# A change to a kernel

A Trainium2 kernel in raw Bass. Each change is traced through the code before it is run; then its result is given, and at the end why.

## The inputs

From the reference program:

~~~python
kernel_name = 'mk_macaron_d1_jaxref_r4_18c11b'
_drawn_inputs = setup_inputs
def setup_inputs(seed: int=0):
    np.random.seed(seed)
    _w = jnp.asarray
    def _L0_attn_setup():
        import jax, jax.numpy as jnp
        import numpy as np
        import math
        E, N, K, R = (256, 16, 4, 64)
        B, L = (2, 512)
        key = jax.random.key(seed)
        ks = jax.random.split(key, 8)
        gn = lambda k, sh, sc: jax.random.normal(k, sh, dtype=jnp.float32) * sc
        W_z = gn(ks[0], (E, E), E ** (-0.5))
        W_params = gn(ks[1], (R + 2 * N, E), E ** (-0.5))
        conv_w = gn(ks[2], (E, 1, K), 0.5)
        dt_std = R ** (-0.5) * 0.1
        W_dt = jax.random.uniform(ks[3], (E, R), jnp.float32, -dt_std, dt_std)
        b_dt = jnp.full((E,), math.log(math.expm1(0.001)), dtype=jnp.float32)
        A_log = jnp.tile(jnp.log(jnp.arange(1, N + 1, dtype=jnp.float32))[None, :], (E, 1))
        D = jnp.ones((E,), dtype=jnp.float32)
        W_out = gn(ks[4], (E, E), E ** (-0.5))
        x = jax.random.normal(ks[5], (B, L, E), dtype=jnp.float32)
        return dict(x=x, W_z=W_z, W_params=W_params, conv_w=conv_w, W_dt=W_dt, b_dt=b_dt, A_log=A_log, D=D, W_out=W_out)
    _L0_attn_in = _L0_attn_setup()
    def _L0_ffn_setup():
        import jax, jax.numpy as jnp
        import numpy as np
        DIM = 256
        HIDDEN = 768
        SCALE = 1.0 / 127.0
        def _dequant(w_int, dtype):
            return w_int.astype(dtype) * jnp.asarray(SCALE, dtype)
        key = jax.random.key(seed)
        k_x, k_g, k_u, k_d = jax.random.split(key, 4)
        x = jax.random.normal(k_x, (4, 512, DIM), dtype=jnp.float32)
        w_gate = jax.random.randint(k_g, (HIDDEN, DIM), -127, 128, dtype=jnp.int32)
        w_up = jax.random.randint(k_u, (HIDDEN, DIM), -127, 128, dtype=jnp.int32)
        w_down = jax.random.randint(k_d, (DIM, HIDDEN), -127, 128, dtype=jnp.int32)
        return {'x': x, 'w_gate': w_gate, 'w_up': w_up, 'w_down': w_down}
    _L0_ffn_in = _L0_ffn_setup()
    _d = {'L0_attn_x': _L0_attn_in['x'], 'L0_attn_W_z': _L0_attn_in['W_z'], 'L0_attn_W_params': _L0_attn_in['W_params'], 'L0_attn_conv_w': _L0_attn_in['conv_w'], 'L0_attn_W_dt': _L0_attn_in['W_dt'], 'L0_attn_b_dt': _L0_attn_in['b_dt'], 'L0_attn_A_log': _L0_attn_in['A_log'], 'L0_attn_D': _L0_attn_in['D'], 'L0_attn_W_out': _L0_attn_in['W_out'], 'L0_ffn_w_gate': _L0_ffn_in['w_gate'], 'L0_ffn_w_up': _L0_ffn_in['w_up'], 'L0_ffn_w_down': _L0_ffn_in['w_down']}
    _x0 = _d['L0_attn_x']
    _d['L0_attn_x'] = jax.random.normal(jax.random.fold_in(jax.random.key(seed), 1), (16, 1024, 256), dtype=_x0.dtype)
    del _x0
    return _d
def setup_inputs(seed=0):
    import zlib
    import numpy as np
    out = dict(_drawn_inputs(seed))
    spreads = {'L0_attn_b_dt': (-6.907255172729492, 0.6), 'L0_attn_D': (1.0, 0.6)}
    factors = {'L0_attn_W_z': 8.0,
     'L0_attn_W_params': 8.0,
     'L0_attn_conv_w': 8.0,
     'L0_attn_W_dt': 8.0,
     'L0_attn_A_log': 8.0,
     'L0_attn_W_out': 8.0}
    for name, (base, spread) in spreads.items():
        noise = np.random.default_rng([zlib.crc32(name.encode()), seed]).standard_normal(out[name].shape)
        drawn = base * np.exp(spread * noise) if base else spread * noise
        out[name] = jnp.asarray(drawn.astype(out[name].dtype))
    for name, factor in factors.items():
        out[name] = (out[name] * factor).astype(out[name].dtype)
    return out
~~~

## The kernel

This version passes the check below. Parts that the changes do not touch are left out, as marked.

~~~python
from contextlib import ExitStack
import numpy as np
import concourse.bass as bass
from concourse import mybir
ALU = mybir.AluOpType
ACT = mybir.ActivationFunctionType
AX_X = mybir.AxisListType.X
F32 = mybir.dt.float32
F32R = mybir.dt.float32r
F16 = mybir.dt.float16
I32 = mybir.dt.int32
P = 128
B, L, E = 16, 1024, 256
HID = 768
N, KW, R = 16, 4, 64
EH = E // P
CH = 512
NC = L // CH
TJ = CH // P
HM = HID // P
AHEAD, DECAYS = 2, 4
HIDS = 3
TANHS = 4
BANKS = 6
EPS = 1e-5
A_MIN = 1e-5
XS = 1024.0
Q = 127.0
GATE_HALF = 0.5 / (XS * Q)
H_SCALE = 0.25 / (XS * Q) ** 2
OUT_SCALE = 1.0 / Q
C_ROW, CD_ROW = 64, 96
PROWS = CD_ROW + N
LOOP_FROM, LOOP_TO = 2, 14
def steps(b):
    ssm, ffn1, ffn2, ln1 = 0 <= b < B, 0 <= b + 1 < B, 0 <= b - 1 < B, 1 <= b + 2 < B
    at = {q: [] for q in range(2 * N + 4)}
    def put(q, *ev):
        at[q].append(ev)
    def rows(q, lag, f, bt, c):
        put(q, "ln", f, bt, c)
        put(q, "lr", f, bt, c)
        put(q + lag, "lx", f, bt, c)
    def turned(q, f, bt, c):
        put(q, "T", f, bt, c)
        put(q, "Te", f, bt, c)
        if f != 2:
            put(q + 1, "Tl", f, bt, c)
    def hidden(f, bt, q0):
        for c in range(NC):
            for m in range(HM):
                q = q0 + c * (HM + 1) + m
                put(q, "gu", f, bt, c, m)
                put(q, "th", "gu", f, bt, c, m)
                put(q + 1, "sh", f, bt, c, m)
                put(q + 2, "hi", f, bt, c, m)
                put(q + 2, "lo", f, bt, c, m)
    def down(f, bt, c, q):
        for jp in range(2):
            put(q, "dn", f, bt, c, jp)
            put(q + 1, "rs", f, bt, c, jp)
    out = []
    if b == -1:
        for c in range(NC):
            out += [("ld", 0, c)] + [(k, 1, 0, c) for k in ("ln", "lr", "lx", "T", "Te", "Tl")]
    if ffn2:
        put(2, "gate", b - 1)
        for jp in range(2 * NC):
            put(3, "op", b - 1, jp)
            put(4, "ra", b - 1, jp)
        down(2, b - 1, 0, 22)
        down(2, b - 1, 1, 29)
        rows(6, 1, 3, b - 1, 0)
        turned(9, 3, b - 1, 0)
        rows(12, 1, 3, b - 1, 1)
        turned(15, 3, b - 1, 1)
    if ffn1:
        down(1, b + 1, 0, 8)
        down(1, b + 1, 1, 15)
        rows(10, 1, 2, b + 1, 0)
        turned(12, 2, b + 1, 0)
        rows(16, 1, 2, b + 1, 1)
        turned(18, 2, b + 1, 1)
        for c in range(NC):
            put(19, "pm", b + 1, c)
            put(20, "pe", b + 1, c)
        put(21, "pl", b + 1)
        for c in range(NC):
            for h in range(EH):
                put(20 + c, "cv", b + 1, h, c)
                put(20 + c, "th", "cv", b + 1, h, c)
                put(21 + c, "us", b + 1, h, c)
        put(23, "u0", b + 1)
        for h in range(EH):
            for kind, q in (("dt", 22), ("da", 22), ("dl", 23), ("dp", 24), ("df", 25)):
                for c in range(NC):
                    put(q + 2 * h, kind, b + 1, h, c)
        put(28, "dt0", b + 1)
        for h in range(EH):
            for c in range(NC):
                put(25 + h, "rm", b + 1, h, c)
                put(26 + h, "ai", b + 1, h, c)
    if ln1:
        for c in range(NC):
            put(17, "ld", b + 2, c)
        rows(21, 1, 1, b + 2, 0)
        turned(24, 1, b + 2, 0)
        rows(27, 1, 1, b + 2, 1)
        turned(30, 1, b + 2, 1)
    if ssm:
        for c in range(NC):
            for h in range(EH):
                put(4 + c, "z", b, h, c)
                put(4 + c, "th", "z", b, h, c)
                put(5 + c, "zs", b, h, c)
    if ffn1:
        hidden(1, b + 1, 0)
    if ffn2:
        hidden(2, b - 1, 14)
    for q in range(2 * N + 4):
        row, slot = (b, q + AHEAD) if q + AHEAD < 2 * N else (b + 1, q + AHEAD - 2 * N)
        if q < 2 * N and 0 <= row < B:
            out.append(("ex", row, slot // EH, slot % EH))
        if ssm and q < 2 * N:
            out.append(("scan", b, q // EH, q % EH))
        out += at[q]
        if ssm and q < 2 * N:
            if q:
                out.append(("cm", b, (q - 1) // EH, (q - 1) % EH))
            if q % EH == 0:
                out.append(("bc", b, q // EH))
        if ssm and q == 2 * N - 1:
            out.append(("cm", b, N - 1, EH - 1))
    if ffn1:
        for h in range(EH):
            out.append(("d", b + 1, h))
    if ffn2:
        for c in range(NC):
            out.append(("st", b - 1, c))
    return out
class Counts:
    def __init__(self):
        self.at, self.bank, self.prev, self.total, self.was = {}, {}, {}, {}, {}
        last = {}
        self.slope = {}
        count, jobs, order = {}, 0, {}
        for b in range(-1, B + 1):
            for ev in steps(b):
                kind = ev[0]
                if kind == "T" and ev[1] != 2:
                    self.was[ev] = last.get(("gu", ev[3]))
                elif kind == "hi":
                    self.was[ev] = last.get("dn")
                elif kind == "lx":
                    self.was[ev] = last.get("T")
                if kind in ("lx", "T"):
                    assert last.get("row", "T") != kind, "rows are normalised and transposed in turns"
                    last["row"] = kind
                if kind == "gu":
                    last["gu", ev[3]] = ev + ("up",)
                elif kind == "dn":
                    last["dn"] = ev
                elif kind == "T":
                    last["T"] = ev + (EH - 1,)
                for job in self.jobs(ev):
                    k = jobs % BANKS
                    self.bank[job] = k
                    self.at["ready", job] = self.at["free", job] = (k, jobs // BANKS + 1)
                    jobs += 1
                for sem, n in self.increments(ev):
                    for i in range(n):
                        count[sem] = count.get(sem, 0) + 1
                    self.at[sem, ev] = (sem, count[sem])
                    before = order.setdefault(sem, [])
                    self.prev[sem, ev] = list(before[-TANHS:])
                    before.append(ev)
            self.total[b] = dict(count, jobs=jobs)
        one, two = self.total[LOOP_FROM - 1], self.total[LOOP_FROM + 1]
        self.slope = {s: two[s] - one[s] for s in two if s != "jobs"}
        assert (two["jobs"] - one["jobs"]) % BANKS == 0
        self.bank_slope = (two["jobs"] - one["jobs"]) // BANKS
    @staticmethod
    def jobs(ev):
        kind = ev[0]
        if kind == "gu":
            return [ev + ("gate",), ev + ("up",)]
        if kind == "T":
            return [ev + (h,) for h in range(EH)]
        return [ev] if kind in ("dn", "op", "z", "pm", "cv", "dt", "rm") else []
    @staticmethod
    def increments(ev):
        kind = ev[0]
        if kind == "ln":
            return [("stats", 1), ("meanvar", 1)]
        if kind == "Te":
            return [("xhi", EH)] if ev[1] != 2 else []
        if kind == "cm":
            return [("weighted", 1), ("summed", 1)]
        one = {"bc": "c_spread", "gate": "gated", "pe": "c_high", "u0": "u_first", "dt0": "dt_first", "ai": "acc_begun",
               "d": "du", "da": "sp_exp", "dl": "sp_ln", "dp": "sp_sum", "df": "sp_added", "th": "tanh", "hi": "hi",
               "lo": "lo", "lr": "rstd", "lx": "normed", "ex": "decay", "scan": "scanned"}
        if kind in one:
            return [(one[kind], {"gate": EH, "da": 2, "dp": 3, "lr": 4}.get(kind, 1))]
        if kind in ("ld", "st"):
            return [(f"{kind}{ev[2]}", 16)]
        return []
def macaron_kernel(nc, x, W_z, W_params, conv_w, W_dt, b_dt, A_log, D, W_out, w_gate, w_up, w_down, out):
    K = Counts()
    with ExitStack() as ctx:
        def sb(name, shape, dt=F32):
            return ctx.enter_context(nc.sbuf_tensor(name, shape, dt))
        def sem(name):
            return ctx.enter_context(nc.semaphore(name))
        x_in = sb("x_in", [P, NC * TJ, E])
        x_mid = [sb(f"x_mid{i}", [P, NC * TJ, E]) for i in range(2)]
        x_fin = sb("x_fin", [P, NC * TJ, E])
        normed = sb("normed", [P, TJ, E])
        stats = sb("stats", [P, 2, TJ, 6])
# ... lines 219 to 225 left out
        hid = sb("hid", [P, HIDS, CH])
        hid_hi = sb("hid_hi", [P, HM, CH], F16)
        hid_lo = sb("hid_lo", [P, HM, CH], F16)
        zs = sb("zs", [P, EH, L])
        u = [sb(f"u{i}", [P, EH, 2 + L]) for i in range(2)]
        du = sb("du", [P, EH, L])
        dt = [sb(f"dt{i}", [P, EH, 1 + L]) for i in range(2)]
        params = sb("params", [P, L])
        c_parts = [sb(f"c_parts{i}", [P, L], F32R) for i in range(2)]
# ... lines 235 to 241 left out
        wu_t = sb("wu_t", [P, EH, HID], F16)
        wd_t = sb("wd_t", [P, HM, E], F16)
        wz_t = sb("wz_t", [P, EH, E])
        wp_t = sb("wp_t", [P, EH, PROWS])
# ... lines 246 to 262 left out
        flat = ring[:].rearrange("p s n -> p (s n)")
        st_g = flat[:, 0:HM * E]
        st_u = flat[:, HM * E:2 * HM * E]
        st_d = flat[:, 2 * HM * E:3 * HM * E]
        o = 3 * HM * E
        st_z, st_o = flat[:, o:o + EH * E], flat[:, o + EH * E:o + 2 * EH * E]
        o += 2 * EH * E
        st_p, st_dt = flat[:, o:o + E], flat[:, o + E:o + E + EH * R]
        work = [ctx.enter_context(nc.psum_tensor(f"work{i}", [P, CH], F32)) for i in range(BANKS)]
        c_bank = ctx.enter_context(nc.psum_tensor("c_bank", [P, L], F32))
        ready = [sem(f"bank_ready{i}") for i in range(BANKS)]
        free = [sem(f"bank_free{i}") for i in range(BANKS)]
        S = {s: sem(s) for s in K.slope}
        w_landed, w_set, w_turned, w_kept = sem("w_landed"), sem("w_set"), sem("w_turned"), sem("w_kept")
        s_ident, s_exp, s_set, s_flag, s_fix = sem("s_ident"), sem("s_exp"), sem("s_set"), sem("s_flag"), sem("s_fix")
        def wait(eng, what, step, turn, less=0, apart=False):
            if (what, step) not in K.at:
                return
            s, n = K.at[what, step]
            n -= less
            if what in ("ready", "free"):
                s, slope = (ready if what == "ready" else free)[s], K.bank_slope
            else:
                s, slope = S[s], K.slope[s]
            if turn is not None:
                n = eng.to_reg(turn * slope + n) if apart else turn * slope + n
                if apart:
                    eng.wait_ge(s_set, 1)
            eng.wait_ge(s, n)
        def wait_before(eng, what, step, back, turn):
            before = K.prev[what, step]
            if len(before) >= back:
                wait(eng, what, before[-back], turn)
        def bank(job):
            return work[K.bank[job]]
        def done(job):
            return ready[K.bank[job]]
        def freed(job):
            return free[K.bank[job]]
        def parts(eng, part):
            for b in range(-1, LOOP_FROM):
                part(b, None)
            with eng.Fori(0, (LOOP_TO - LOOP_FROM) // 2) as turn:
                for b in (LOOP_FROM, LOOP_FROM + 1):
                    part(b, turn)
            for b in range(LOOP_TO, B + 1):
                part(b, None)
        def row(b, turn):
            return b if turn is None else turn * 2 + b
        weight_loads = 13
        groups = 8 + 3 + 1 + 1 + 1 + 1 + 1
        block = ctx.enter_context(nc.Block())
        @block.sync
        def _(sp):
            for dst, src in (
                (st_g.bitcast(I32).rearrange("p (m e) -> p m e", m=HM), w_gate.rearrange("(m p) e -> p m e", p=P)),
                (st_u.bitcast(I32).rearrange("p (m e) -> p m e", m=HM), w_up.rearrange("(m p) e -> p m e", p=P)),
                (st_d.bitcast(I32).rearrange("p (h k) -> p h k", h=EH), w_down.rearrange("(h p) k -> p h k", p=P)),
                (st_z.rearrange("p (h e) -> p h e", h=EH), W_z.rearrange("(h p) e -> p h e", p=P)),
# ... lines 322 to 331 left out
            def part(b, turn):
                for ev in steps(b):
                    if ev[0] == "ld":
                        _, bt, c = ev
                        wait(sp, "free", ("dn", 1, bt - 1, c, 1), turn)
                        src = x[row(bt, turn)].rearrange("(c j p) e -> c p j e", c=NC, p=P)[c]
                        sp.dma_start(x_in[:, c * TJ:(c + 1) * TJ, :], src).then_inc(S[f"ld{c}"], 16)
                    elif ev[0] == "st":
                        _, bt, c = ev
                        wait(sp, "free", ("dn", 2, bt, c, 1), turn)
                        dst = out[row(bt, turn)].rearrange("(c j p) e -> c p j e", c=NC, p=P)[c]
                        sp.dma_start(dst, x_fin[:, c * TJ:(c + 1) * TJ, :]).then_inc(S[f"st{c}"], 16)
            parts(sp, part)
            for c in range(NC):
                sp.wait_ge(S[f"st{c}"], 16 * B)
        @block.tensor
        def _(pe):
# ... lines 349 to 351 left out
            def turn_group(blocks):
                nonlocal n
                if n >= BANKS:
                    pe.wait_ge(w_kept, n - BANKS + 1)
                for i, src in enumerate(blocks):
                    k, m = src.shape
                    last = pe.transpose(work[n % BANKS][0:m, i * P:i * P + k], src, ident[0:k, 0:k])
                last.then_inc(w_turned, 1)
                n += 1
            for w in (st_g, st_u):
                for k in range(EH):
                    for m0 in (0, 4):
                        turn_group([w[:, m * E + k * P:m * E + (k + 1) * P] for m in range(m0, min(m0 + 4, HM))])
            for m0 in range(0, HM, 2):
                turn_group([st_d[:, h * HID + m * P:h * HID + (m + 1) * P] for m in (m0, m0 + 1) for h in range(EH)])
            for w in (st_z, st_o):
# ... lines 368 to 376 left out
            def part(b, turn):
                def take(job):
                    s, n = K.at["free", job]
                    if n > 1:
                        n -= 1
                        pe.wait_ge(free[s], n if turn is None else turn * K.bank_slope + n)
                    return bank(job)
                for ev in steps(b):
                    kind = ev[0]
                    if kind == "T":
                        wait(pe, "normed", ("lx",) + ev[1:], turn)
                        for h in range(EH):
                            job = ev + (h,)
# ... lines 390 to 392 left out
                            last.then_inc(done(job), 1)
                    elif kind == "gu":
                        _, f, bt, c, m = ev
                        wait(pe, "free", ("T", 1 if f == 1 else 3, bt, c, EH - 1), turn)
                        for w, name in ((wg_t, "gate"), (wu_t, "up")):
                            job = ev + (name,)
                            dst = take(job)
                            for k in range(EH):
                                for i, part_ in enumerate((xt_hi[c], xt_lo[c])):
                                    last = pe.matmul(dst[:], w[:, k, m * P:(m + 1) * P], part_[:, k, :],
                                                     start=(k == 0 and i == 0), stop=(k == EH - 1 and i == 1))
                            last.then_inc(done(job), 1)
                    elif kind == "dn":
                        _, f, bt, c, jp = ev
                        wait(pe, "lo", ("lo", f, bt, c, HM - 1), turn)
                        dst = take(ev)
                        for j in range(2):
                            t = (2 * jp + j) * P
                            for m in range(HM):
                                for i, part_ in enumerate((hid_hi, hid_lo)):
                                    last = pe.matmul(dst[:, j * E:(j + 1) * E], part_[:, m, t:t + P], wd_t[:, m, :],
                                                     start=(m == 0 and i == 0), stop=(m == HM - 1 and i == 1))
                        last.then_inc(done(ev), 1)
                    elif kind == "op":
                        _, bt, jp = ev
                        wait(pe, "gated", ("gate", bt), turn)
                        dst = take(ev)
                        for j in range(2):
# ... lines 421 to 463 left out
                    elif kind == "bc":
                        _, bt, s = ev
                        wait(pe, "free", ("pm", bt, NC - 1), turn)
                        if s:
                            wait(pe, "weighted", ("cm", bt, s - 1, EH - 1), turn)
                        else:
                            wait(pe, "weighted", ("cm", bt - 1, N - 1, EH - 1), turn)
                        for c in range(NC):
                            last = pe.matmul(c_bank[:, c * CH:(c + 1) * CH], pick[C_ROW:P, s:s + 1].to_broadcast([P - C_ROW, P]),
# ... lines 473 to 476 left out
        def _(act):
# ... lines 478 to 481 left out
            def part(b, turn):
                for ev in steps(b):
                    kind = ev[0]
                    if kind == "lx":
# ... lines 486 to 488 left out
                        wait(act, "ready", K.was[ev], turn)
                        wait(act, "rstd", ("lr",) + ev[1:], turn)
                        for j in range(TJ):
                            last = nc.scalar.activation(normed[:, j, :], src[:, c * TJ + j, :], ACT.Identity,
                                                        bias=shift[:, slot, j:j + 1], scale=rstd[:, slot, j:j + 1])
                        last.then_inc(S["normed"], 1)
                    elif kind == "Te":
                        _, f, bt, c = ev
                        for h in range(EH):
                            job = ("T", f, bt, c, h)
                            wait(act, "ready", job, turn)
                            if f == 2:
                                if h == 0:
                                    wait(act, "ready", ("z", bt - 1, EH - 1, NC - 1), turn)
                                nc.scalar.activation(xt[:, h, KW - 1 + c * CH:KW - 1 + (c + 1) * CH], bank(job)[:],
                                                     ACT.Copy).then_inc(freed(job), 1)
# ... lines 505 to 508 left out
                    elif kind == "th":
# ... lines 510 to 512 left out
                        if len(before) == TANHS:
                            was = before[0][1:]
                            wait(act, "free", was + ("gate",) if was[0] == "gu" else was, turn)
                        slot = K.at["tanh", ev][1] % TANHS
                        nc.scalar.activation(tanh[:, slot, :], bank(job)[:], ACT.Tanh,
                                             scale=GATE_HALF if ev[1] == "gu" else 0.5).then_inc(S["tanh"], 1)
                    elif kind == "hi":
                        _, f, bt, c, m = ev
                        wait(act, "free", ("gu",) + ev[1:] + ("up",), turn)
                        if m == 0:
                            wait(act, "ready", K.was[ev], turn)
                        slot = K.at["hi", ev][1] % HIDS
                        nc.scalar.activation(hid_hi[:, m, :], hid[:, slot, :], ACT.Copy).then_inc(S["hi"], 1)
                    elif kind == "pe":
                        _, bt, c = ev
                        job = ("pm", bt, c)
                        wait(act, "ready", job, turn)
                        wait(act, "ready", ("rm", bt - 1, EH - 1, c), turn)
                        wait(act, "c_spread", ("bc", bt - 2, N - 1), turn)
                        src, t = bank(job), slice(c * CH, (c + 1) * CH)
                        nc.scalar.activation(params[0:R, t], src[0:R, :], ACT.Copy)
# ... lines 534 to 537 left out
                    elif kind == "da":
                        _, bt, h, c = ev
                        job = ("dt",) + ev[1:]
                        wait(act, "ready", job, turn)
                        wait(act, "scanned", ("scan", bt - 2, N - 1, EH - 1), turn)
                        y = dt[bt % 2][:, h, 1 + c * CH:1 + (c + 1) * CH]
                        nc.scalar.activation(y, bank(job)[:], ACT.Abs).then_inc(S["sp_exp"], 1)
                        wait(act, "sp_added", ("df", bt, h - 1, c) if h else ("df", bt - 1, EH - 1, c), turn)
                        nc.scalar.activation(sp_r[:, c, :], bank(job)[:], ACT.Relu).then_inc(freed(job), 1)
                        wait(act, "sp_exp", ev, turn, less=1)
                        nc.scalar.activation(y, y, ACT.Exp, scale=-1.0).then_inc(S["sp_exp"], 1)
                    elif kind == "dl":
                        _, bt, h, c = ev
                        wait(act, "sp_exp", ("da", bt, h, c), turn)
                        wait(act, "sp_sum", ("dp", bt, h - 1, c) if h else ("dp", bt - 1, EH - 1, c), turn)
                        nc.scalar.activation(sp_l[:, c, :], dt[bt % 2][:, h, 1 + c * CH:1 + (c + 1) * CH], ACT.Ln,
                                             bias=1.0).then_inc(S["sp_ln"], 1)
                    elif kind == "ex":
                        _, bt, s, h = ev
                        if s == 0 and h == 0:
                            wait(act, "dt_first", ("dt0", bt), turn)
                        before = K.prev["decay", ev]
                        if len(before) >= DECAYS:
                            wait(act, "scanned", ("scan",) + before[-DECAYS][1:], turn)
                        slot = K.at["decay", ev][1] % DECAYS
                        nc.scalar.activation(decay[:, slot, :], dt[bt % 2][:, h, 0:L], ACT.Exp,
# ... lines 564 to 566 left out
        def _(pool):
# ... lines 568 to 573 left out
            def part(b, turn):
                for ev in steps(b):
                    kind = ev[0]
                    if kind == "lr":
# ... lines 578 to 581 left out
                        if len(before) >= 2:
                            wait(pool, "normed", ("lx",) + before[-2][1:], turn)
                        wait(pool, "meanvar", ("ln",) + ev[1:], turn)
                        nc.gpsimd.tensor_tensor(r, meanvar[:, slot, :, 1], eps[:], ALU.add).then_inc(S["rstd"], 1)
                        wait(pool, "rstd", ev, turn, less=3)
                        nc.gpsimd.tensor_tensor(r, r, minus_half[:], ALU.pow).then_inc(S["rstd"], 1)
                        wait(pool, "rstd", ev, turn, less=2)
                        nc.gpsimd.tensor_tensor(shift[:, slot, :], meanvar[:, slot, :, 0], r, ALU.mult).then_inc(S["rstd"], 1)
                        wait(pool, "rstd", ev, turn, less=1, apart=True)
                        nc.gpsimd.tensor_scalar(shift[:, slot, :], shift[:, slot, :], -1.0, None, ALU.mult).then_inc(S["rstd"], 1)
                    elif kind == "lo":
                        m = ev[4]
                        wait(pool, "hi", ("hi",) + ev[1:], turn)
                        slot = K.at["lo", ev][1] % HIDS
                        nc.gpsimd.tensor_tensor(hid_lo[:, m, :], hid[:, slot, :], hid_hi[:, m, :],
                                                ALU.subtract).then_inc(S["lo"], 1)
                    elif kind == "dp":
                        _, bt, h, c = ev
                        y = dt[bt % 2][:, h, 1 + c * CH:1 + (c + 1) * CH]
                        wait_before(pool, "sp_sum", ev, 1, turn)
                        wait(pool, "sp_ln", ("dl", bt, h, c), turn, apart=True)
                        nc.gpsimd.tensor_scalar(sp_v[:], y, 1.0, 1.0, ALU.add, ALU.subtract).then_inc(S["sp_sum"], 1)
                        wait(pool, "sp_sum", ev, turn, less=2)
# ... lines 605 to 607 left out
                    elif kind == "cm":
                        _, bt, s, h = ev
                        if s == 0 and h == 0:
                            wait(pool, "acc_begun", ("ai", bt, EH - 1, NC - 1), turn)
                        wait(pool, "weighted", ev, turn)
                        wait_before(pool, "summed", ev, 2, turn)
# ... lines 614 to 616 left out
                    elif kind == "d":
                        _, bt, h = ev
                        if h == 0:
                            wait(pool, "u_first", ("u0", bt), turn)
                        wait(pool, "scanned", ("scan", bt - 1, N - 1, h), turn)
                        nc.gpsimd.tensor_tensor(du[:, h, :], u[bt % 2][:, h, 1:1 + L], u[bt % 2][:, h, 0:L],
                                                ALU.subtract).then_inc(S["du"], 1)
            parts(pool, part)
        @block.vector
        def _(dve):
            own = 0
            def then(ins):
                nonlocal own
                own += 1
                ins.then_inc(w_set, 1)
                dve.wait_ge(w_set, own)
# ... lines 633 to 660 left out
            def keep(copies):
                nonlocal n
                dve.wait_ge(w_turned, n + 1)
                for dst, src in copies(work[n % BANKS]):
                    last = nc.vector.tensor_copy(dst, src)
                last.then_inc(w_kept, 1)
                n += 1
# ... lines 668 to 686 left out
            def program(with_tiny):
                def part(b, turn):
                    for ev in steps(b):
                        kind = ev[0]
                        if kind == "ln":
# ... lines 692 to 694 left out
                            if f == 1:
                                wait(dve, f"ld{c}", ("ld", bt, c), turn)
                            elif f == 2:
                                wait(dve, "free", ("dn", 1, bt, c, 1), turn)
                            else:
                                wait(dve, "free", ("op", bt, 2 * c + 1), turn)
                            before = K.prev["meanvar", ev]
                            if len(before) >= 2:
                                wait(dve, "normed", ("lx",) + before[-2][1:], turn)
                            for j in range(TJ):
                                last = nc.vector.bn_stats(stats[:, slot, j, :], src[:, c * TJ + j, :])
# ... lines 706 to 710 left out
                        elif kind == "Tl":
                            _, f, bt, c = ev
                            for h in range(EH):
                                job = ("T",) + ev[1:] + (h,)
                                if h == 0:
                                    wait(dve, "xhi", ("Te",) + ev[1:], turn)
                                nc.vector.scalar_tensor_tensor(xt_lo[c][:, h, :], bank(job)[:], XS, xt_hi[c][:, h, :],
                                                               ALU.mult, ALU.subtract).then_inc(freed(job), 1)
                        elif kind == "sh":
                            gu = ("gu",) + ev[1:]
                            wait(dve, "tanh", ("th",) + gu, turn)
                            i = K.at["lo", ("lo",) + ev[1:]][1] % HIDS
                            wait_before(dve, "lo", ("lo",) + ev[1:], HIDS, turn)
                            nc.vector.scalar_tensor_tensor(hid[:, i, :], tanh[:, K.at["tanh", ("th",) + gu][1] % TANHS, :], 1.0,
                                                           bank(gu + ("gate",))[:], ALU.add,
                                                           ALU.mult).then_inc(freed(gu + ("gate",)), 1)
                            wait(dve, "free", gu + ("gate",), turn)
                            wait(dve, "ready", gu + ("up",), turn)
                            nc.vector.scalar_tensor_tensor(hid[:, i, :], hid[:, i, :], H_SCALE, bank(gu + ("up",))[:],
                                                           ALU.mult, ALU.mult).then_inc(freed(gu + ("up",)), 1)
                        elif kind == "rs":
                            _, f, bt, c, jp = ev
# ... lines 733 to 739 left out
                        elif kind == "ra":
                            _, bt, jp = ev
                            job = ("op", bt, jp)
                            t = slice(2 * jp, 2 * jp + 2)
                            wait(dve, f"st{jp // 2}", ("st", bt - 1, jp // 2), turn)
                            wait(dve, "ready", job, turn)
                            nc.vector.tensor_tensor(
                                x_fin[:, t, :].rearrange("p j e -> p (j e)"), bank(job)[:],
                                x_mid[bt % 2][:, t, :].rearrange("p j e -> p (j e)"), ALU.add).then_inc(freed(job), 1)
                        elif kind == "gate":
                            _, bt = ev
                            wait(dve, "summed", ("cm", bt, N - 1, EH - 1), turn)
                            for h in range(EH):
                                nc.vector.scalar_tensor_tensor(acc[bt % 2][:, h, :], acc[bt % 2][:, h, :], 0.25, zs[:, h, :],
                                                               ALU.mult, ALU.mult).then_inc(S["gated"], 1)
                        elif kind == "zs":
                            _, bt, h, c = ev
                            job = ("z",) + ev[1:]
                            wait(dve, "tanh", ("th",) + job, turn)
                            wait(dve, "gated", ("gate", bt - 1), turn)
                            nc.vector.scalar_tensor_tensor(zs[:, h, c * CH:(c + 1) * CH], tanh[:, K.at["tanh", ("th",) + job][1] % TANHS, :], 1.0,
                                                           bank(job)[:], ALU.add, ALU.mult).then_inc(freed(job), 1)
# ... lines 762 to 769 left out
                        elif kind == "us":
                            _, bt, h, c = ev
                            job = ("cv",) + ev[1:]
                            wait(dve, "tanh", ("th",) + job, turn)
                            wait(dve, "du", ("d", bt - 2, EH - 1), turn)
                            nc.vector.scalar_tensor_tensor(u[bt % 2][:, h, 2 + c * CH:2 + (c + 1) * CH],
                                                           tanh[:, K.at["tanh", ("th",) + job][1] % TANHS, :], 1.0, bank(job)[:],
                                                           ALU.add, ALU.mult).then_inc(freed(job), 1)
                        elif kind == "u0":
                            _, bt = ev
                            wait(dve, "free", ("cv", bt, EH - 1, 0), turn)
                            nc.vector.tensor_copy(u[bt % 2][:, :, 1:2], u[bt % 2][:, :, 2:3]).then_inc(S["u_first"], 1)
                        elif kind == "df":
                            _, bt, h, c = ev
                            y = dt[bt % 2][:, h, 1 + c * CH:1 + (c + 1) * CH]
                            wait(dve, "free", ("dt",) + ev[1:], turn)
                            wait(dve, "sp_sum", ("dp",) + ev[1:], turn)
                            nc.vector.tensor_tensor(y, sp_r[:, c, :], y, ALU.add).then_inc(S["sp_added"], 1)
                        elif kind == "dt0":
                            _, bt = ev
                            for h in range(EH):
                                wait(dve, "sp_added", ("df", bt, h, 0), turn)
                            nc.vector.tensor_copy(dt[bt % 2][:, :, 0:1], dt[bt % 2][:, :, 1:2]).then_inc(S["dt_first"], 1)
                        elif kind == "ai":
                            _, bt, h, c = ev
                            job = ("rm",) + ev[1:]
                            t = acc[bt % 2][:, h, c * CH:(c + 1) * CH]
                            wait(dve, "ready", job, turn)
                            wait(dve, "u_first", ("u0", bt), turn)
                            nc.vector.tensor_tensor(t, bank(job)[:], u[bt % 2][:, h, 1 + c * CH:1 + (c + 1) * CH],
                                                    ALU.mult).then_inc(freed(job), 1)
# ... lines 801 to 803 left out
                        elif kind == "scan":
                            _, bt, s, h = ev
                            i, a = K.at["scanned", ev][1] % 2, K.at["decay", ("ex",) + ev[1:]][1] % DECAYS
                            if s == 0:
                                wait(dve, "du", ("d", bt, h), turn)
                            wait(dve, "decay", ("ex",) + ev[1:], turn)
                            was = K.prev["scanned", ev][-2:]
                            if len(was) == 2:
                                wait(dve, "weighted", ("cm",) + was[0][1:], turn)
                            scan = nc.vector.tensor_tensor_scan(g[:, i, :], du[:, h, :], decay[:, a, :], 0.0, ALU.add, ALU.mult)
                            if not with_tiny:
                                scan.then_inc(S["scanned"], 1)
                                continue
                            _, k = K.at["scanned", ev]
                            at = 4 * (k - 1) if turn is None else turn * (4 * K.slope["scanned"]) + 4 * (k - 1)
                            scan.then_inc(s_fix, 1)
                            if len(was) == 2:
                                wait(dve, "summed", ("cm",) + was[0][1:], turn)
                            v = cg[:, i, :]
                            nc.vector.scalar_tensor_tensor(v, dt[bt % 2][:, h, 0:L], tiny[:, h, s:s + 1], u[bt % 2][:, h, 1:1 + L],
                                                           ALU.mult, ALU.mult).then_inc(s_fix, 1)
                            dve.wait_ge(s_fix, at + 2)
                            nc.vector.tensor_tensor_scan(v, decay[:, a, :], v, 0.0, ALU.mult, ALU.add).then_inc(s_fix, 1)
                            dve.wait_ge(s_fix, at + 3)
                            nc.vector.tensor_scalar(g[:, i, :], g[:, i, :], kept[:, h, s:s + 1], None, ALU.mult).then_inc(s_fix, 1)
                            dve.wait_ge(s_fix, at + 4)
                            nc.vector.tensor_tensor(g[:, i, :], g[:, i, :], v, ALU.add).then_inc(S["scanned"], 1)
                        elif kind == "cm":
                            _, bt, s, h = ev
                            i = K.at["weighted", ev][1] % 2
                            wait(dve, "scanned", ("scan",) + ev[1:], turn)
                            wait(dve, "c_spread", ("bc", bt, s), turn)
                            was = K.prev["weighted", ev][-2:]
                            if len(was) == 2:
# ... lines 838 to 845 left out
INS = ("L0_attn_x", "L0_attn_W_z", "L0_attn_W_params", "L0_attn_conv_w", "L0_attn_W_dt", "L0_attn_b_dt", "L0_attn_A_log",
       "L0_attn_D", "L0_attn_W_out", "L0_ffn_w_gate", "L0_ffn_w_up", "L0_ffn_w_down")
def kernel(**inputs):
    import concourse.bacc as bacc
    from concourse.bass_utils import run_bass_kernel_spmd
    nc = bacc.Bacc("TRN2", target_bir_lowering=False, num_devices=1, dynamic_dma_scratch_size=1024)
    arrays, args = {}, []
    for name in INS:
        a = np.ascontiguousarray(inputs[name])
        arrays[name] = a
        args.append(nc.dram_tensor(name, a.shape, mybir.dt.from_np(a.dtype), kind="ExternalInput").ap())
    out = nc.dram_tensor("out", (B, L, E), F32, kind="ExternalOutput").ap()
    macaron_kernel(nc, *args, out)
    return run_bass_kernel_spmd(nc, [arrays], core_ids=[0]).results[0]["out"]
~~~

## The check

Each version is built for the chip and then run in the instruction-level simulator with its race detector on. The run must end, and the outputs must be finite and agree with the reference within bounds. A version can fail by a data race, a semaphore race, a deadlock, NaN or inf, wrong values, a read of memory that it has not written, or a refusal by the build. The simulator fills memory that was never written with NaN and refuses most reads of bytes that still belong to an earlier tile. The race detector takes semaphore waits and drains, with what follows from them, as order. Queue order serves between TensorE's matmuls and transposes, except in the row-tile case below; on another engine it does not order a compute instruction's write after an earlier compute instruction's read, whatever the distance. It also counts as data races, when nothing orders them, two engines on one PSUM bank and 32-partition quadrant, reads included; two matmuls from different row tiles of one tiling mode into one bank and quadrant; and two Pool instructions in which different Q7 cores both read or both write the same 16 partitions, the cores being counted from each operand's start partition. A wait on an engine's compute instruction covers its earlier compute instructions. Most reads of SBUF or PSUM bytes last written under another tensor's name are refused, padding included.

## Change 1, to the kernel above

~~~diff
--- before.py
+++ after.py
@@ -32,112 +32,96 @@
 C_ROW, CD_ROW = 64, 96
 PROWS = CD_ROW + N
 LOOP_FROM, LOOP_TO = 2, 14
+AT = {
+    "gate": [2], "op": [3, 3.1, 3.2, 3.3], "ra": [4, 4.1, 4.2, 4.3],
+    "dn1": [8, 8.1, 15, 15.1], "rs1": [9, 9.1, 16, 16.1], "dn2": [22, 22.1, 29, 29.1], "rs2": [23, 23.1, 30, 30.1],
+    "ln3": [6, 12], "lr3": [6, 12], "lx3": [7, 13], "T3": [9, 15], "Te3": [9, 15], "Tl3": [10, 16],
+    "ln2": [10, 16.2], "lr2": [10, 16.2], "lx2": [11, 17], "T2": [12, 18], "Te2": [12, 18],
+    "ln1": [21, 27], "lr1": [21, 27], "lx1": [22, 28], "T1": [24, 30], "Te1": [24, 30], "Tl1": [25, 31],
+    "pm": [19, 19], "pe": [20, 20], "pl": [21],
+    "cv": [20, 21, 20, 21], "thcv": [20, 21, 20, 21], "us": [21, 22, 21, 22], "u0": [23],
+    "dt": [22, 22, 24, 24], "da": [22, 22, 24, 24], "dl": [23, 23, 25, 25], "dp": [24, 24, 26, 26], "df": [25, 25, 27, 27],
+    "dt0": [28], "rm": [25, 25, 26, 26], "ai": [26, 26, 27, 27],
+    "z": [4, 5, 4, 5], "thz": [4, 5, 4, 5], "zs": [5, 6, 5, 6],
+    "gu1": [0, 7], "gu2": [14, 21], "st": [35, 35], "ld": [17, 17], "d": [34, 34],
+    "bc": [.9] * 16, "cm": [1.9], "ex": [-.1],
+}
+PACE = {"gu1": 1, "gu2": 1}
+LAGS = {"th": .1, "sh": 1, "hi": 2, "lo": 2.1}
 def steps(b):
     ssm, ffn1, ffn2, ln1 = 0 <= b < B, 0 <= b + 1 < B, 0 <= b - 1 < B, 1 <= b + 2 < B
-    at = {q: [] for q in range(2 * N + 4)}
-    def put(q, *ev):
-        at[q].append(ev)
-    def rows(q, lag, f, bt, c):
-        put(q, "ln", f, bt, c)
-        put(q, "lr", f, bt, c)
-        put(q + lag, "lx", f, bt, c)
-    def turned(q, f, bt, c):
-        put(q, "T", f, bt, c)
-        put(q, "Te", f, bt, c)
-        if f != 2:
-            put(q + 1, "Tl", f, bt, c)
-    def hidden(f, bt, q0):
+    out = []
+    def put(name, i, *ev):
+        out.append((AT[name][i], len(out), ev))
+    def rows(f, bt):
+        for c in range(NC):
+            for kind in ("ln", "lr", "lx", "T", "Te") + (("Tl",) if f != 2 else ()):
+                put(f"{kind}{f}", c, kind, f, bt, c)
+    def hidden(f, bt):
         for c in range(NC):
             for m in range(HM):
-                q = q0 + c * (HM + 1) + m
-                put(q, "gu", f, bt, c, m)
-                put(q, "th", "gu", f, bt, c, m)
-                put(q + 1, "sh", f, bt, c, m)
-                put(q + 2, "hi", f, bt, c, m)
-                put(q + 2, "lo", f, bt, c, m)
-    def down(f, bt, c, q):
-        for jp in range(2):
-            put(q, "dn", f, bt, c, jp)
-            put(q + 1, "rs", f, bt, c, jp)
-    out = []
+                q = AT[f"gu{f}"][c] + m * PACE[f"gu{f}"]
+                for lag, ev in ((0, ("gu",)), (LAGS["th"], ("th", "gu")), (LAGS["sh"], ("sh",)), (LAGS["hi"], ("hi",)),
+                                (LAGS["lo"], ("lo",))):
+                    out.append((q + lag, len(out), ev + (f, bt, c, m)))
+    def down(f, bt):
+        for c in range(NC):
+            for jp in range(2):
+                put(f"dn{f}", 2 * c + jp, "dn", f, bt, c, jp)
+                put(f"rs{f}", 2 * c + jp, "rs", f, bt, c, jp)
+    if ssm:
+        for q in range(2 * N):
+            out.append((q, -1, ("scan", b, q // EH, q % EH)))
+            out.append((q + AT["cm"][0], len(out), ("cm", b, q // EH, q % EH)))
+        for s in range(N):
+            out.append((EH * s + AT["bc"][s], len(out), ("bc", b, s)))
+        for h in range(EH):
+            for c in range(NC):
+                put("z", EH * h + c, "z", b, h, c)
+                put("thz", EH * h + c, "th", "z", b, h, c)
+                put("zs", EH * h + c, "zs", b, h, c)
+    for q in range(2 * N):
+        row, slot = (b, q + AHEAD) if q + AHEAD < 2 * N else (b + 1, q + AHEAD - 2 * N)
+        if 0 <= row < B:
+            out.append((q + AT["ex"][0], len(out), ("ex", row, slot // EH, slot % EH)))
+    if ffn2:
+        put("gate", 0, "gate", b - 1)
+        for jp in range(2 * NC):
+            put("op", jp, "op", b - 1, jp)
+            put("ra", jp, "ra", b - 1, jp)
+        rows(3, b - 1)
+        hidden(2, b - 1)
+        down(2, b - 1)
+        for c in range(NC):
+            put("st", c, "st", b - 1, c)
+    if ffn1:
+        hidden(1, b + 1)
+        down(1, b + 1)
+        rows(2, b + 1)
+        for c in range(NC):
+            put("pm", c, "pm", b + 1, c)
+            put("pe", c, "pe", b + 1, c)
+        put("pl", 0, "pl", b + 1)
+        for h in range(EH):
+            for c in range(NC):
+                i = EH * h + c
+                put("cv", i, "cv", b + 1, h, c)
+                put("thcv", i, "th", "cv", b + 1, h, c)
+                put("us", i, "us", b + 1, h, c)
+                for kind in ("dt", "da", "dl", "dp", "df", "rm", "ai"):
+                    put(kind, i, kind, b + 1, h, c)
+            put("d", h, "d", b + 1, h)
+        put("u0", 0, "u0", b + 1)
+        put("dt0", 0, "dt0", b + 1)
+    if ln1:
+        for c in range(NC):
+            put("ld", c, "ld", b + 2, c)
+        rows(1, b + 2)
+    first = []
     if b == -1:
         for c in range(NC):
-            out += [("ld", 0, c)] + [(k, 1, 0, c) for k in ("ln", "lr", "lx", "T", "Te", "Tl")]
-    if ffn2:
-        put(2, "gate", b - 1)
-        for jp in range(2 * NC):
-            put(3, "op", b - 1, jp)
-            put(4, "ra", b - 1, jp)
-        down(2, b - 1, 0, 22)
-        down(2, b - 1, 1, 29)
-        rows(6, 1, 3, b - 1, 0)
-        turned(9, 3, b - 1, 0)
-        rows(12, 1, 3, b - 1, 1)
-        turned(15, 3, b - 1, 1)
-    if ffn1:
-        down(1, b + 1, 0, 8)
-        down(1, b + 1, 1, 15)
-        rows(10, 1, 2, b + 1, 0)
-        turned(12, 2, b + 1, 0)
-        rows(16, 1, 2, b + 1, 1)
-        turned(18, 2, b + 1, 1)
-        for c in range(NC):
-            put(19, "pm", b + 1, c)
-            put(20, "pe", b + 1, c)
-        put(21, "pl", b + 1)
-        for c in range(NC):
-            for h in range(EH):
-                put(20 + c, "cv", b + 1, h, c)
-                put(20 + c, "th", "cv", b + 1, h, c)
-                put(21 + c, "us", b + 1, h, c)
-        put(23, "u0", b + 1)
-        for h in range(EH):
-            for kind, q in (("dt", 22), ("da", 22), ("dl", 23), ("dp", 24), ("df", 25)):
-                for c in range(NC):
-                    put(q + 2 * h, kind, b + 1, h, c)
-        put(28, "dt0", b + 1)
-        for h in range(EH):
-            for c in range(NC):
-                put(25 + h, "rm", b + 1, h, c)
-                put(26 + h, "ai", b + 1, h, c)
-    if ln1:
-        for c in range(NC):
-            put(17, "ld", b + 2, c)
-        rows(21, 1, 1, b + 2, 0)
-        turned(24, 1, b + 2, 0)
-        rows(27, 1, 1, b + 2, 1)
-        turned(30, 1, b + 2, 1)
-    if ssm:
-        for c in range(NC):
-            for h in range(EH):
-                put(4 + c, "z", b, h, c)
-                put(4 + c, "th", "z", b, h, c)
-                put(5 + c, "zs", b, h, c)
-    if ffn1:
-        hidden(1, b + 1, 0)
-    if ffn2:
-        hidden(2, b - 1, 14)
-    for q in range(2 * N + 4):
-        row, slot = (b, q + AHEAD) if q + AHEAD < 2 * N else (b + 1, q + AHEAD - 2 * N)
-        if q < 2 * N and 0 <= row < B:
-            out.append(("ex", row, slot // EH, slot % EH))
-        if ssm and q < 2 * N:
-            out.append(("scan", b, q // EH, q % EH))
-        out += at[q]
-        if ssm and q < 2 * N:
-            if q:
-                out.append(("cm", b, (q - 1) // EH, (q - 1) % EH))
-            if q % EH == 0:
-                out.append(("bc", b, q // EH))
-        if ssm and q == 2 * N - 1:
-            out.append(("cm", b, N - 1, EH - 1))
-    if ffn1:
-        for h in range(EH):
-            out.append(("d", b + 1, h))
-    if ffn2:
-        for c in range(NC):
-            out.append(("st", b - 1, c))
-    return out
+            first += [("ld", 0, c)] + [(k, 1, 0, c) for k in ("ln", "lr", "lx", "T", "Te", "Tl")]
+    return first + [ev for _, _, ev in sorted(out)]
 class Counts:
     def __init__(self):
         self.at, self.bank, self.prev, self.total, self.was = {}, {}, {}, {}, {}
~~~

### Trace

**Step 1. The diff, hunk by hunk.**
- `AT`, `PACE` and `LAGS` are new tables of numeric positions, paces and lags for the events other than `scan`, some of them fractional.
- `steps(b)` now appends `(position, len(out), event)` and returns the sorted list. Before, it appended into `at[q]` and walked q. Scans carry index -1.
- `hidden`, `down` and `rows` now append whole groups. Append order is ssm, `ex`, ffn2 (rows 3, hidden 2, down 2, `st`), ffn1 (hidden 1, down 1, rows 2, `pm` ... `df`, `ai`, `d`), ln1.
- No buffer, shape, operand, wait or increment changes. What changes is the program order of the compute engines, and with it `K.at` and `K.bank`.

**Step 2. Does the sort raise or lose an event?** Scan keys `(q, -1)` are distinct in q, and every other index is a distinct `len(out)`, so event tuples are never compared. The number of events per b is unchanged: 12 `gu` per f, 4 `dn` per f, 32 `scan`, `cm` and `ex`, 16 `bc`. The `BANKS` assertion on the slope still sees the same total. Closed.

**Step 3. Does the "in turns" assertion hold?** Positions of `lx` and `T`: lx3 7, T3 9, lx2 11, T2 12, lx3 13, T3 15, lx2 17, T2 18, lx1 22, T1 24, lx1 28, T1 30. They alternate, and the two rounds of `first` at b = -1 alternate too. Closed by `last["row"] = kind`.

**Step 4. Float ties.** `cm(q-1)` is at `(q-1) + 1.9` and `bc` at `2s + .9`. Rounding may swap them. `bc` runs on PE, `cm` on DVE and Pool, and each has its own semaphore. `bc(s)` waits for `cm(s-1)`, and `cm(s)` at 2s+1.9 waits for `bc(s)`. A swap changes no engine's own order. The last `cm` sits at 32.9, before `d` at 34 and `st` at 35. Closed.

**Step 5. hid_hi reuse.** First `hi` of each chunk: 2, 9, 16, 23. Last `dn` before them: the previous step's 29.1, then 8.1, 15.1, 22.1. Last `lo` of each chunk: 7.1, 14.1, 21.1, 28.1, with `dn` at 8, 15, 22, 29. `K.was[ev] = last.get("dn")` names the right matmul in each case. Closed.

**Step 6. Banks near q = 3 to 5.** The jobs run m0, m1, m2 (two each), op0, m3 (two), op1, op2, op3, z00, z10, m4 (two). Six jobs before z00 is op0, which `ra0` frees at position 4, after z00 in the list. Could this lock? `ra0` is on DVE and waits only for `ready` of op0 and for `st`. DVE has nothing before it that needs z00; `zs` is at 5. m4's up bank is op1's, freed by `ra1` at 4.1, and nothing on DVE ahead of it needs m4. Closed.

So an event may wait for one later in the list, and what matters is each engine's own order. The remaining forward waits need the same test.

**Step 7. Banks from 7 to 23.** At 9, T3 takes the banks of the first `gu` of chunk 1 (freed at 8), and n2 takes those of n1 (freed by `sh` at 9). At 15, dn1 takes p0's, freed by `sh` p0 at 15 after `th` p0 at 14.1. At 22, r1 takes cv00 and cv10 (freed at 21), and dn2b at 22.1 takes cv11, freed by `us` at 22. Each freeing event has its inputs ready. Closed.

**Step 8. The softplus chain, which contains a forward wait.** ACT runs `da`, with
`wait(act, "sp_added", ("df", bt, h - 1, c) if h else ("df", bt - 1, EH - 1, c), turn)`.
For h = 1, c = 0, i = 2 and `AT["da"][2]` = 24. It waits for `df` of h = 0, c = 0, at `AT["df"][0]` = 25. What does DVE have to get through before that `df`?

Take b = 1, the first step with both ffn2 (row 0) and ffn1 (row 2). `gu2` of chunk 1 starts at 21, so m = 3 is at 24, its `th` at 24 + .1 and its `sh` at 24 + 1 = 25.
- ACT order: `da(2,1,0)` at 24, `da(2,1,1)` at 24, then `th` of gu(2,0,1,3) at 24.1.
- DVE order at 25: `scan`, then by append index. `hidden(2, b - 1)` is appended in the ffn2 block, before the ffn1 loop that appends `df`. So `sh(2,0,1,3)` comes before `df(2,0,0)`.

**Step 9. The waits around the cycle.**
- DVE at `sh(2,0,1,3)`: `wait(dve, "tanh", ("th",) + gu, turn)`. The tanh count reaches that value only when ACT has run that very `th`, since tanh counts are numbered in ACT's order.
- ACT reaches that `th` only after `da(2,1,0)`, which sits in `eng.wait_ge` on `sp_added` at the count of `df(2,0,0)`.
- `df(2,0,0)` is the instruction that raises it, and it follows `sh(2,0,1,3)` in DVE's stream.

Each waits for the other. Could anything else raise `sp_added`? `increments` gives it only to `df`, one each, all on DVE, and later ones follow too. Could `th` pass `da`? The Trainium skill's PSUM page states that ScalarE and VectorE queues are strict FIFO, and a wait at the sequencer holds what follows. The cycle does not depend on timing.

**Step 10. Did the former order avoid this?** There `at[25]` got `df` from the ffn1 block, and `hidden(2, ...)` was called last, so `df(…,0,0)` stood before `sh`. DVE released ACT, then waited for tanh. The append order of the new function reverses that pair. This resolves why the same wait was harmless before.

**Step 11. Can something fail sooner?** At b = -1 and b = 0 there is no hidden 2. Hidden 1 ends its `sh` at 13, far from 24, so `da` at 24 meets only `df` at 25, behind DVE work such as the scan, whose `ex` was issued two slots earlier. Those steps get through. Buffer reuse is guarded by waits keyed on event names and `K.prev`; tanh slots near 21 check out (`th` r0 at 21.1 waits for cv00, freed by `us` at 21). Some waits of `Te`, `pm`, `dt`, `rm` and `rs` are in left-out parts, so a race there is not excluded, but none is shown.

**Step 12. Weighing.** Only one fault is established: the ACT and DVE cycle at b = 1, between `da(2,1,0)` and `sh(2,0,1,3)`, certain on every schedule. No operand or space changed, so a build refusal is unlikely. The forecast is that the run stops with ACT waiting on `sp_added` and DVE waiting on `tanh`.

Verdict before the run: it deadlocks (chance of passing: 3 in 100).

### Result

The version deadlocked.

~~~text
DeadlockException: Deadlock detected!
simulate(): machine quiescent with 24 timeline(s) still parked — deadlock:
  core 0 I-15462: parked on SemWait { wait: SyncWait { sync_type: semaphore, id: 119, ant_name: Some("tanh"), wait_mode: sem_ge_imm, wait_value: Some(66), wait_reg: None }, receive_overhead_ns: 11 }
  core 0 I-1590: parked on SemWait { wait: SyncWait { sync_type: semaphore, id: 106, ant_name: Some("bank_free0"), wait_mode: sem_ge_imm, wait_value: Some(31), wait_reg: None }, receive_overhead_ns: 29 }
  core 0 I-5279: parked on SemWait { wait: SyncWait { sync_type: semaphore, id: 127, ant_name: Some("sp_added"), wait_mode: sem_ge_imm, wait_value: Some(9), wait_reg: None }, receive_overhead_ns: 8 }
[cut]
~~~

## Trying a fix

Step 8 found it. ACT's `sp_added` wait for 9 is `df(2,0,0)`; DVE's `tanh` wait for 66 is `sh(2,0,1,3)`; PE's `bank_free0` wait for 31 is the next `gu`, needing that `sh`. While both h = 1 `da` stay ahead of that `th` in ACT's order, both chunks' h = 0 `df` must precede that `sh` in DVE's order.

~~~diff
--- before.py
+++ after.py
@@ -41,5 +41,5 @@
     "pm": [19, 19], "pe": [20, 20], "pl": [21],
     "cv": [20, 21, 20, 21], "thcv": [20, 21, 20, 21], "us": [21, 22, 21, 22], "u0": [23],
-    "dt": [22, 22, 24, 24], "da": [22, 22, 24, 24], "dl": [23, 23, 25, 25], "dp": [24, 24, 26, 26], "df": [25, 25, 27, 27],
+    "dt": [22, 22, 24, 24], "da": [22, 22, 24, 24], "dl": [23, 23, 25, 25], "dp": [24, 24, 26, 26], "df": [24.9, 24.9, 27, 27],
     "dt0": [28], "rm": [25, 25, 26, 26], "ai": [26, 26, 27, 27],
     "z": [4, 5, 4, 5], "thz": [4, 5, 4, 5], "zs": [5, 6, 5, 6],
~~~

At 24.9 both h = 0 `df` precede `sh` at 25, and their inputs come from `dl` at 23 and `dp` at 24, neither needing the blocked `th` at 24.1. ACT can then finish both `da` and run that `th`. No count or bank assignment changes. Bank reuse from 24 to 30 recounts without a cycle. The remaining risk is a race or lock in later rows resting on left-out waits. Chance of passing: 82 in 100.

The patched version passed the check.

The pass confirms the ACT and DVE cycle; the patched version was not run on a chip. The patch cures the fault and keeps the table and the sort. For the h = 0 `df`, which wait on Pool's `dp`, it differs from the original order: they now stand before the scan at 25 in DVE's stream, where they used to follow it. Appending `hidden(2, b - 1)` after the ffn1 events would also put those `df` before that `sh` at 25, but was not run.

## Why change 1 failed

The deciding rule comes from the code: each engine runs its events in list order, and only `df` raises `sp_added`. The original kernel has the same waits, but there `hidden` was put last, so `df` preceded `sh` at 25. A chip would likely hang too (not run), because the Trainium skill's PSUM page makes these queues strict FIFO.

The trace in hindsight. Steps 8 and 9 decided it and hold; the trace had not computed the counts of that `df` and that `th`. Step 10 rightly names the put order that protected the earlier kernel. Step 11 left races in omitted lines open; the pass of the patched version leaves the simulator with no complaint there for that order. The bank arithmetic of steps 6 and 7 recounts correctly for the positions it samples.

To carry over. When a table and a sort replace a hand-built event order, compare the tie order at equal positions per engine. For each wait on an event placed later in the list, check what the releasing engine must pass first.
